# A change to a kernel

A Trainium2 kernel in raw Bass. Each change is traced through the code before it is run; then its result is given, and at the end why.

## The inputs

From the reference program:

~~~python
kernel_name = 'mk_macaron_d1_jaxref_r4_7d5bcb'
_drawn_inputs = setup_inputs
def setup_inputs(seed: int=0):
    np.random.seed(seed)
    _w = jnp.asarray
    def _L0_attn_setup():
        import jax, jax.numpy as jnp
        import numpy as np
        LOCAL_RADIUS = 127
        TOKENS_PER_BLOCK = 16
        NEG = -1000000000.0
        def _concat_3_blocks(x):
            p = jnp.pad(x, [(0, 0), (1, 1), (0, 0), (0, 0), (0, 0)])
            return jnp.concatenate([p[:, :-2], p[:, 1:-1], p[:, 2:]], axis=2)
        def _softmax_with_extra_logit(x, axis=-1):
            m = jnp.maximum(jax.lax.stop_gradient(x.max(axis, keepdims=True)), 0)
            unnorm = jnp.exp(x - m)
            denom = unnorm.sum(axis, keepdims=True) + jnp.exp(-m)
            return unnorm / denom
        key = jax.random.key(seed)
        ks = jax.random.split(key, 5)
        B, L, D, H, dh = (2, 1024, 256, 16, 64)
        return {'x': jax.random.normal(ks[0], (B, L, D), jnp.float32), 'Wq': jax.random.normal(ks[1], (D, H, dh), jnp.float32) * 0.02, 'Wk': jax.random.normal(ks[2], (D, H, dh), jnp.float32) * 0.02, 'Wv': jax.random.normal(ks[3], (D, H, dh), jnp.float32) * 0.02, 'Wo': jax.random.normal(ks[4], (H, dh, D), jnp.float32) * 0.02}
    _L0_attn_in = _L0_attn_setup()
    def _L0_ffn_setup():
        import jax, jax.numpy as jnp
        import numpy as np
        EPS = 1e-08
        def _ternary_linear(x, w):
            alpha = jnp.mean(jnp.abs(w))
            w_t = jnp.sign(w) * (jnp.abs(w) > 0.5 * alpha).astype(w.dtype)
            w_q = w + jax.lax.stop_gradient(w_t - w)
            d = x.shape[-1]
            rms = jnp.sqrt(jnp.sum(x * x, axis=-1, keepdims=True)) / jnp.sqrt(jnp.asarray(d, x.dtype))
            x_norm = x / (rms + EPS)
            return jnp.einsum('bsd,fd->bsf', x_norm, w_q)
        key = jax.random.key(seed)
        k1, k2, k3 = jax.random.split(key, 3)
        d_model, d_ff = (256, 1024)
        B, S = (4, 1024)
        x = jax.random.normal(k1, (B, S, d_model), dtype=jnp.float32)
        w_up = jax.random.normal(k2, (d_ff, d_model), dtype=jnp.float32) * 0.02
        w_down = jax.random.normal(k3, (d_model, d_ff), dtype=jnp.float32) * 0.02
        return {'x': x, 'w_up': w_up, 'w_down': w_down}
    _L0_ffn_in = _L0_ffn_setup()
    _d = {'L0_attn_x': _L0_attn_in['x'], 'L0_attn_Wq': _L0_attn_in['Wq'], 'L0_attn_Wk': _L0_attn_in['Wk'], 'L0_attn_Wv': _L0_attn_in['Wv'], 'L0_attn_Wo': _L0_attn_in['Wo'], 'L0_ffn_w_up': _L0_ffn_in['w_up'], 'L0_ffn_w_down': _L0_ffn_in['w_down']}
    _x0 = _d['L0_attn_x']
    _d['L0_attn_x'] = jax.random.normal(jax.random.fold_in(jax.random.key(seed), 1), (4, 2048, 256), dtype=_x0.dtype)
    del _x0
    return _d
def setup_inputs(seed=0):
    import zlib
    import numpy as np
    out = dict(_drawn_inputs(seed))
    spreads = {}
    factors = {'L0_attn_Wq': 2.959, 'L0_attn_Wk': 3.139}
    for name, (base, spread) in spreads.items():
        noise = np.random.default_rng([zlib.crc32(name.encode()), seed]).standard_normal(out[name].shape)
        drawn = base * np.exp(spread * noise) if base else spread * noise
        out[name] = jnp.asarray(drawn.astype(out[name].dtype))
    for name, factor in factors.items():
        out[name] = (out[name] * factor).astype(out[name].dtype)
    return out
~~~

## The kernel

This version passes the check below. Parts that the changes do not touch are left out, as marked.

~~~python
import concourse.bass as bass
import numpy as np
from concourse import mybir
from contextlib import ExitStack
F32 = mybir.dt.float32
# ... lines 6 to 11 stand in the diff
AX_XY = mybir.AxisListType.XY
RMAX = bass.bass_isa.ReduceOp.max
RADD = bass.bass_isa.ReduceOp.add
P = 128
D = 256
KD = D // P
FF = 1024
NF = FF // P
H, DH = 16, 64
HD = H * DH
NPAIR = H // 2
# ... lines 23 to 25 left out
TB = 4
TOK = TB * P
NTILE = NBLK // TB
GROUP = 16
GPB = P // GROUP
LN_EPS = 1e-5
RMS_EPS = 1e-8
# ... lines 33 to 38 stand in the diff
        def sb(name, shape, dt):
            return ctx.enter_context(nc.sbuf_tensor(name, shape, dt))
        self.x = sb("x_resident", [P, FRONT + NBLK + BEHIND, D], F32)
        self.w_up = sb("w_up_ternary_T", [P, KD, FF], F16)
        self.w_down = sb("w_down_ternary_T", [P, NF, D], F16)
# ... lines 44 to 50 stand in the diff
        self.qk_scale = sb("qk_scale", [P, 1], F32)
        self.neg_qk_scale = sb("neg_qk_scale", [P, 1], F32)
        self.vo_scale = sb("vo_scale", [P, 1], F32)
    def block(self, n):
        return self.x[:, FRONT + n, :] if isinstance(n, int) else self.x[:, bass.ds(n + FRONT, 1), :].rearrange("p a d -> p (a d)")
def prepare(nc, w, x_in, wq, wk, wv, wo, w_up, w_down):
    with ExitStack() as ctx:
        def sb(name, shape, dt):
            return ctx.enter_context(nc.sbuf_tensor(name, shape, dt))
        def sem(name):
            return ctx.enter_context(nc.semaphore(name))
# ... lines 62 to 64 left out
        tern_up = sb("tern_up", [P, NF, D], F16)
        tern_down = sb("tern_down", [P, KD, FF], F16)
        positive = sb("positive", [P, NF * D], F16)
# ... lines 68 to 75 left out
        turned = [ctx.enter_context(nc.psum_tensor(f"turned{i}", [P, 4, P], F16)) for i in range(2)]
        up_loaded, down_loaded, raw_loaded = sem("up_loaded"), sem("down_loaded"), [sem(f"raw_{n}_loaded") for n in "qkvo"]
        x_loaded = sem("first_x_loaded")
        pool_step, consts_ready = sem("pool_step"), sem("consts_ready")
# ... lines 80 to 100 left out
        def _(pool):
            for t in (w.ident32, w.ident16, w.mask):
                nc.gpsimd.memset(t[:], 0.0).then_inc(pool_step, 1)
            nc.gpsimd.memset(w.group16[:], 1.0).then_inc(pool_step, 1)
            pool.wait_ge(pool_step, 4)
            for t in (w.ident32, w.ident16):
                nc.gpsimd.affine_select(out=t[:], in_=t[:], compare_op=ALU.not_equal, fill=1.0, base=0,
                                        pattern=[[-1, P]], channel_multiplier=1).then_inc(consts_ready, 1)
            nc.gpsimd.affine_select(out=w.group16[:], in_=w.group16[:], compare_op=ALU.is_ge, fill=0.0,
                                    base=0, pattern=[[-GROUP, GPB]], channel_multiplier=1).then_inc(pool_step, 1)
            pool.wait_ge(pool_step, 5)
# ... lines 112 to 122 stand in the diff
            nc.gpsimd.partition_all_reduce(wmax_all[:], wmax[:], P, RMAX).then_inc(wmax_everywhere, 1)
        @block.vector
        def _(dve):
            steps = [0]
            def step(ins):
                steps[0] += 1
                ins.then_inc(dve_step, 1)
# ... lines 130 to 144 left out
            for n, (src, dst) in enumerate(((raw_up, tern_up), (raw_down, tern_down))):
# ... lines 146 to 148 left out
                nc.vector.scalar_tensor_tensor(out=flat_out, in0=flat_in, scalar=thr[:, n:n + 1], in1=positive[:],
                                               op0=ALU.is_gt, op1=ALU.subtract).then_inc(tern_ready, 1)
# ... lines 151 to 161 left out
            step(nc.vector.scalar_tensor_tensor(out=w.qk_scale[:], in0=pow2[:, 0:1], scalar=DH ** -0.5,
                                                in1=pow2[:, 1:2], op0=ALU.mult, op1=ALU.mult))
            nc.vector.tensor_scalar(w.neg_qk_scale[:], w.qk_scale[:], -1.0, None, ALU.mult)
            nc.vector.tensor_tensor(w.vo_scale[:], pow2[:, 2:3], pow2[:, 3:4], ALU.mult)
            for n, dst in enumerate([*w.wqkv, w.wo]):
                flat = dst[:].rearrange("p s a b -> p s (a b)")
                dve.wait_ge(high_ready, n + 1)
                nc.vector.scalar_tensor_tensor(out=flat[:, LO], in0=raw[n][:], scalar=inv2[:, n:n + 1],
# ... lines 170 to 176 stand in the diff
                    pe.wait_ge(turn_copied, n - 1)
                for j in range(4):
                    m = (4 * n + j) % 16
                    if n < 4:
                        k, f = divmod(m, NF)
                        src = tern_up[:, f, k * P:(k + 1) * P]
                    else:
                        f, k = divmod(m, KD)
                        src = tern_down[:, k, f * P:(f + 1) * P]
                    last = nc.tensor.transpose(turned[n % 2][:, j, :], src, w.ident16[:])
                last.then_inc(turn_done, 1)
        @block.scalar
        def _(act):
            up = w.w_up[:].rearrange("p k f -> p (k f)")
            down = w.w_down[:].rearrange("p f d -> p (f d)")
            for n in range(8):
                act.wait_ge(turn_done, n + 1)
                dst = (up if n < 4 else down)[:, (n % 4) * 512:(n % 4 + 1) * 512]
                nc.scalar.activation(dst, turned[n % 2][:].rearrange("p a b -> p (a b)"),
                                     ACT.Copy).then_inc(turn_copied, 1)
            act.wait_ge(inv2_ready, 1)
            for n, dst in enumerate([*w.wqkv, w.wo]):
                nc.scalar.activation(dst[:, HI].rearrange("p a b -> p (a b)"), raw[n][:], ACT.Copy,
                                     scale=inv2[:, n:n + 1]).then_inc(high_ready, 1)
def ffn_phase(nc, w, x_in=None, out=None):
    first = x_in is not None
    tag = "a" if first else "c"
    with ExitStack() as ctx:
        def sb(name, shape, dt):
            return ctx.enter_context(nc.sbuf_tensor(f"{name}_{tag}", shape, dt))
        def psum(name, shape, dt=F32):
            return ctx.enter_context(nc.psum_tensor(f"{name}_{tag}", shape, dt))
        def sem(name):
            return ctx.enter_context(nc.semaphore(f"{name}_{tag}"))
# ... lines 211 to 219 left out
        xt = [[sb(f"xT{s}{b}", [P, KD, TOK], F16) for b in range(2)] for s in "hl"]
        h = sb("h", [P, NF, TOK], F32)
        hs = [[sb(f"h{s}{b}", [P, NF, TOK], F16) for b in range(2)] for s in "hl"]
# ... lines 223 to 235 left out
        xn2s = [sb(f"x_normed2{s}", [P, TB, D], F16) for s in "hl"]
# ... lines 237 to 245 left out
        turned, xhi_ready, xlo_ready = sem("turned"), sem("xhi_ready"), sem("xlo_ready")
# ... lines 247 to 253 left out
        def separate(eng):
            eng.sem_inc(passed, 1)
        block = ctx.enter_context(nc.Block())
        def tiles(eng, step):
            step(0, 0)
            step(1, 1)
            with eng.Fori(1, NTILE // 2 - 1) as pair:
                step(pair * 2, 0)
                step(pair * 2 + 1, 1)
            for t in range(NTILE - 2, NTILE + (2 if first else 1)):
                step(t, t % 2)
# ... lines 265 to 267 left out
        def _(sp):
            if first:
                src = x_in.rearrange("b (n p) d -> p (b n) d", p=P)
                def load(t, b):
                    if not known(t) or t >= PRELOADED + 2:
                        sp.wait_ge(x_loaded[b], (t - b) * 8 - 16)
                        separate(sp)
# ... lines 275 to 282 left out
            if out is not None:
                dst = out.rearrange("b (n p) d -> p (b n) d", p=P)
                with sp.Fori(0, NTILE) as t:
                    sp.wait_ge(y_added, t * TB + TB)
                    separate(sp)
# ... lines 288 to 291 left out
        def _(pool):
# ... lines 293 to 299 left out
            def h_lo(t, b, c):
# ... lines 301 to 303 left out
                f = slice(2 * c, 2 * c + 2)
                nc.gpsimd.tensor_tensor(hs[LO][b][:, f], h[:, f], hs[HI][b][:, f],
                                        ALU.subtract).then_inc(hlo_ready, 1)
            def step(t, b):
                busy = not known(t) or t < NTILE
                earlier = first and (not known(t) or t >= 2)
                if known(t) and t == 0:
                    if first:
                        pool.sem_inc(xn2lo_ready, 1)
# ... lines 313 to 324 left out
                if earlier:
                    pool.wait_ge(xn2hi_ready, t - 1)
                    pool.wait_ge(g_done, t - 1)
                    nc.gpsimd.tensor_tensor(xn2s[LO][:], xn2[:], xn2s[HI][:], ALU.subtract).then_inc(xn2lo_ready, 1)
# ... lines 329 to 331 left out
            tiles(pool, step)
        @block.vector
        def _(dve):
            count = {"base": 0, "n": 0}
            def step_of(ins):
                count["n"] += 1
                ins.then_inc(dve_step, 1)
                dve.wait_ge(dve_step, count["base"] + count["n"])
            def normalise_begin(t, b):
                if first and (not known(t) or t >= PRELOADED):
                    dve.wait_ge(x_loaded[b], (t - b) * 8)
                    separate(dve)
# ... lines 344 to 346 left out
                separate(dve)
# ... lines 348 to 354 left out
            def normalise_end(t):
# ... lines 356 to 360 left out
                if not known(t) or t >= 1:
                    dve.wait_ge(turned, t * 2)
# ... lines 363 to 365 left out
            def x_lo(t, b):
                for k in range(KD):
                    dve.wait_ge(xhi_ready, t * 2 + k + 1)
                    nc.vector.tensor_tensor(xt[LO][b][:, k], xT_ps[:, k], xt[HI][b][:, k],
# ... lines 370 to 394 left out
            def second_begin(t):
                dve.wait_ge(y_added, t * TB + TB)
                separate(dve)
# ... lines 398 to 400 left out
                separate(dve)
# ... lines 402 to 411 left out
            def g_split(t):
                dve.wait_ge(g_done, t + 2)
                at = (slice(t * TB * GPB, (t + 1) * TB * GPB) if known(t) else bass.ds(t * (TB * GPB), TB * GPB))
                step_of(nc.vector.tensor_copy(w.g[:, :, HI, at], g_ps[:]))
                nc.vector.tensor_tensor(w.g[:, :, LO, at], g_ps[:], w.g[:, :, HI, at],
                                        ALU.subtract).then_inc(g_copied, 1)
            def step(t, b):
# ... lines 419 to 422 left out
                if known(t) and t == 0:
                    if first:
                        dve.sem_inc(g_copied, 1)
# ... lines 426 to 457 left out
            with dve.Fori(1, NTILE // 2 - 1) as pair:
                count["base"], count["n"] = (pair - 1) * per_round + before, 0
# ... lines 460 to 462 left out
            count["base"], count["n"] = before + per_round * (NTILE // 2 - 2), 0
# ... lines 464 to 466 left out
        def _(pe):
            def turn(t):
                for k in range(KD):
# ... lines 470 to 475 left out
                    last.then_inc(turned, 1)
            def up(t, b, pair):
                if pair == 0:
                    pe.wait_ge(xlo_ready, t * 2 + 2)
                for f in (2 * pair, 2 * pair + 1):
# ... lines 481 to 483 left out
                    for k in range(KD):
                        for s in (HI, LO):
# ... lines 486 to 496 left out
            def down(t, b, c):
# ... lines 498 to 500 left out
                for f in range(NF):
                    if c == 0 and f % 2 == 0:
                        pe.wait_ge(hlo_ready, t * 4 + f // 2 + 1)
                    for s in (HI, LO):
# ... lines 505 to 508 left out
            def side(t):
                pe.wait_ge(xn2lo_ready, t + 2)
                pe.wait_ge(g_copied, t + 1)
                for k in range(KD):
                    for c in range(TB):
                        for s in (HI, LO):
                            last = nc.tensor.matmul(g_ps[:, k, c * GPB:(c + 1) * GPB],
                                                    xn2s[s][:, c, k * P:(k + 1) * P], w.group16[:],
                                                    start=(s == HI), stop=(s == LO))
                last.then_inc(g_done, 1)
            def step(t, b):
                if known(t) and t == 0:
                    if first:
                        pe.sem_inc(g_done, 1)
# ... lines 523 to 535 left out
            tiles(pe, step)
        @block.scalar
        def _(act):
            def x_hi(t, b):
                for k in range(KD):
                    act.wait_ge(turned, t * 2 + k + 1)
                    if not known(t) or t >= 2:
                        act.wait_ge(up_done, (t - 1) * NF)
                    nc.scalar.activation(xt[HI][b][:, k], xT_ps[:, k], ACT.Copy).then_inc(xhi_ready, 1)
            def hidden(t, b, pair):
# ... lines 546 to 550 left out
                both = slice(2 * pair, 2 * pair + 2)
# ... lines 552 to 554 left out
                nc.scalar.activation(hs[HI][b][:, both], h[:, both], ACT.Copy).then_inc(hhi_ready, 1)
# ... lines 556 to 558 left out
            def step(t, b):
                if known(t) and t == 0:
                    x_hi(0, 0)
                for pair in range(4):
# ... lines 563 to 566 left out
                    if pair == 1 and first and (not known(t) or t >= 2):
                        act.wait_ge(xn2_ready, (t - 1) * TB)
                        act.wait_ge(g_done, t - 1)
                        nc.scalar.activation(xn2s[HI][:], xn2[:], ACT.Copy).then_inc(xn2hi_ready, 1)
            tiles(act, step)
def attention_phase(nc, w):
    V1, Q0, XTR, Q1, K0, YT1, K1, OUTP, YT0, V0 = PLAIN = range(10)
    SK0, SK1, SV0, SV1 = range(10, 14)
    FIRST_ORDER = [SK1, V1, Q0, XTR, Q1, SV1, K0, YT1, K1, OUTP, YT0, V0]
    LAST_ORDER = [V1, Q0, XTR, Q1, K0, YT1, K1, OUTP, SK0, YT0, V0, SV0]
# ... lines 577 to 581 left out
    LAST_SIDE = {13: SK0, 15: SV0}
    TURNS = (XTR, YT1, YT0)
    KEYS, QUERIES, VALUES = (K0, K1, SK0, SK1), (Q0, Q1), (V0, V1, SV0, SV1)
    SECOND = (K1, Q1, V1, SK1, SV1, YT1)
    N_PIECES = {k: 1 if k in TURNS else 4 if k == OUTP else 2 for k in range(14)}
    NI = len(PLAIN)
    RING = 4
    SIDE = RING
    U = RING * H
# ... lines 591 to 597 stand in the diff
    PRE_ITEMS = len(PRE)
    PRE_KEYS = sum(kind in KEYS for kind in PRE_ORDER)
    with ExitStack() as ctx:
        def sb(name, shape, dt):
            return ctx.enter_context(nc.sbuf_tensor(name, shape, dt))
        def psum(name, shape, dt=F32):
            return ctx.enter_context(nc.psum_tensor(name, shape, dt))
        def sem(name):
            return ctx.enter_context(nc.semaphore(name))
        stats = sb("b_stats", [P, 6], F32)
        mv = sb("b_mean_var", [P, 2], F32)
        var_eps = sb("b_var_eps", [P, 1], F32)
        minus_half = sb("b_minus_half", [P, 1], F32)
        rstd = sb("b_rstd", [P, 1], F32)
        xn = sb("b_x_normed", [P, D], F32)
        xt = [sb(f"b_xT{n}", [P, KD, 2, P], F16) for n in range(2)]
        staged = sb("staged", [P, 2, HD], F16)
# ... lines 615 to 622 stand in the diff
        extra = sb("extra_logit", [P, 2, H], F32)
        denom = sb("denominator", [P, H // 2], F32)
        rden = sb("inv_denominator", [P, H // 2], F32)
        y = [sb(f"y{n}", [P, HD // 2], F32) for n in range(2)]
        yt = sb("yT_parts", [P, 2, NPAIR, P], F16)
        score_ps = [psum(f"score_ps{n}", [P, 4 * P]) for n in range(2)]
        turn_ps = [psum(f"turn_ps{n}", [P, 4 * P]) for n in range(2)]
        y_ps = [psum(f"y_ps{n}", [P, HD // 2]) for n in range(2)]
        item_ps = [psum(f"item_ps{n}", [P, 4 * P]) for n in range(2)]
        class Events:
            def __init__(self, name, ahead=0):
                self.sem, self.ahead = sem(name), ahead
            def wait(self, eng, n):
# ... lines 636 to 646 stand in the diff
        item_done = sem("item_done")
        hi_done = sem("hi_done")
        lo_done = sem("lo_done")
        var_done, rstd_done, xn_done = sem("b_var_done"), sem("b_rstd_done"), sem("b_xn_done")
        k_copied, q_copied = sem("k_copied"), sem("q_copied")
        dve_step, cleared, half_set = sem("b_dve_step"), sem("b_cleared"), sem("half_set")
        y_cleared = sem("y_cleared")
        passed = sem("b_passed")
        block = ctx.enter_context(nc.Block())
        def separate(eng):
            eng.sem_inc(passed, 1)
        class At:
            def __init__(self, b, i):
                self.first, self.last = (isinstance(i, int) and i == 0), (isinstance(i, int) and i == ROUNDS - 1)
                self.round = b * ROUNDS + i
                self.heads = self.round * U
                self.halves = self.round * (2 * RING)
                self.blocks = self.round * RING
                sides = b * 4 + (0 if self.first else 2)
                self.items = self.round * (NI * RING) + (sides + PRE_ITEMS)
                self.his = self.round * ((NI - 1) * RING) + (sides + PRE_ITEMS)
                self.keys = self.round * (2 * RING) + (b * 2 + (PRE_KEYS if self.first else PRE_KEYS + 1))
                self.orders = [PLAIN] * RING
                if self.first:
                    self.orders = [FIRST_ORDER] + [PLAIN] * (RING - 1)
                if self.last:
                    self.orders = [PLAIN] * (RING - 1) + [LAST_ORDER]
# ... lines 674 to 686 left out
            def place(self, j, kind):
# ... lines 688 to 695 left out
        class End(At):
            def __init__(self):
                self.first = self.last = False
                self.heads, self.halves, self.blocks = NBLK * H, NBLK * 2, NBLK
                self.items = PRE_ITEMS + 4 * BATCH + NI * NBLK
                self.his = PRE_ITEMS + 4 * BATCH + (NI - 1) * NBLK
# ... lines 702 to 706 left out
        def side_item(at, j, h):
            if at.first and j == 0:
                return FIRST_SIDE.get(h)
            if at.last and j == RING - 1:
                return LAST_SIDE.get(h)
# ... lines 712 to 715 left out
        def due(at, u):
            j, h = divmod(u, H)
            if u == 0:
                return [] if at.first else [(-1, k) for _, k in finished(at, -1, H - 1)]
            return finished(at, j, h - 1) if h else finished(at, j - 1, H - 1)
        def due_late(at, u):
            return finished(at, RING - 1, H - 1) if at.last and u == U - 1 else []
        def batches(eng, body):
            with eng.Fori(0, BATCH) as b:
                body(At(b, 0), b)
# ... lines 726 to 744 stand in the diff
        def _(sp):
            def copy_keys(slot, c):
                cols = slice(512 * c, 512 * c + 512)
                for parity in range(2):
                    for part in range(2):
                        rows, to = slice(64 * parity, 64 * parity + 64), slice(64 * part, 64 * part + 64)
                        sp.dma_start(kr[to, slot, :, parity, cols], staged[rows, :, cols]).then_inc(k_copied, 16)
            def copy_queries(which, c):
                cols = slice(512 * c, 512 * c + 512)
                for parity in range(2):
                    for part in range(2):
                        rows, to = slice(64 * parity, 64 * parity + 64), slice(64 * part, 64 * part + 64)
                        sp.dma_start(qs[to, which, parity, cols], staged[rows, part, cols]).then_inc(q_copied, 16)
            keys = queries = 0
            for index, (kind, n) in enumerate(PRE):
                if kind in KEYS:
# ... lines 761 to 763 left out
                    copy_keys(SIDE if kind == SK0 else n, int(kind in SECOND))
# ... lines 765 to 771 left out
            def keys_item(at, j, kind, slot, copied):
                sp.wait_ge(lo_done, at.item(j, kind) + 1)
                separate(sp)
                sp.wait_ge(k_copied, copied * DUPS)
                separate(sp)
                copy_keys(slot, int(kind in SECOND))
            def body(at, b):
                for j in range(RING):
                    scores_done.wait(sp, at.heads + H * j - 1)
                    separate(sp)
                    copied = at.keys_before(j)
                    for kind in at.orders[j]:
                        if kind in QUERIES:
                            c = int(kind in SECOND)
                            sp.wait_ge(lo_done, at.item(j, kind) + 1)
                            separate(sp)
                            sp.wait_ge(q_copied, ((at.blocks + j + 1) * 2 + c) * DUPS)
                            separate(sp)
                            copy_queries((j + 1) % 2, c)
                        elif kind in (K0, K1):
                            keys_item(at, j, kind, (j + 2) % RING, copied)
                            copied = copied + 1
                        elif kind in (SK0, SK1):
                            if kind == SK0:
                                scores_done.wait(sp, at.heads + H * j + H // 2 - 1)
                                separate(sp)
                            keys_item(at, j, kind, SIDE, copied)
# ... lines 799 to 802 left out
        @block.gpsimd
        def _(pool):
            nc.gpsimd.memset(minus_half[:], -0.5).then_inc(half_set, 1)
            pool.wait_ge(half_set, 1)
            def inverse_deviation(n):
                pool.wait_ge(var_done, n + 1)
                nc.gpsimd.tensor_tensor(rstd[:], var_eps[:], minus_half[:], ALU.pow).then_inc(rstd_done, 1)
# ... lines 810 to 826 stand in the diff
        @block.tensor
        def _(pe):
            def parts(out, left, right, tiles, n):
                for k in tiles:
                    for m, (a, b) in enumerate(((HI, HI), (HI, LO), (LO, HI))):
                        last = nc.tensor.matmul(out, left(k, a), right(k, b), start=(k == 0 and m == 0),
                                                stop=(k == n - 1 and m == 2))
                return last
            def bank_free(index, gap):
                pe.wait_ge(lo_done, index - (gap - 1))
            def project(kind, bank, source, pieces=(0, 1)):
                c = int(kind in SECOND)
                if kind not in VALUES:
                    wt = w.wqkv[1 if kind in KEYS else 0]
                    for r in range(4):
                        if r // 2 in pieces:
                            cols = slice((4 * c + r) * P, (4 * c + r + 1) * P)
                            last = parts(bank[:, r * P:(r + 1) * P], lambda k, s: wt[:, s, k, cols], source, range(KD), KD)
                else:
                    cols = slice(512 * c, 512 * c + 512)
                    last = parts(bank[:], source, lambda k, s: w.wqkv[2][:, s, k, cols], pieces, KD)
# ... lines 848 to 854 left out
            def turn_y(h, e):
                bank = y_ps[h]
                y_done.wait(pe, e)
# ... lines 858 to 870 left out
            def scores(at, u):
                j, h = divmod(u, H)
                pair, parity = divmod(h, 2)
                max_done.wait(pe, at.heads + u - 2)
                if h == 0:
                    pe.wait_ge(k_copied, at.keys_before(j) * DUPS)
                    pe.wait_ge(q_copied, (at.blocks + j + 1) * 2 * DUPS)
                if h == H // 2 and at.first and j == 0:
                    pe.wait_ge(k_copied, (at.keys_before(j) + 1) * DUPS)
# ... lines 880 to 889 stand in the diff
                        last = nc.tensor.matmul(out[:, t * P:(t + n) * P], q, kr[:, slot:slot + n, part, parity, cols],
                                                start=not started, stop=(not todo and part == LO),
                                                skip_group_check=True)
                        started = True
# ... lines 894 to 900 stand in the diff
            def values(at, v):
                j, h = divmod(v, H)
                if h == 0:
                    pe.wait_ge(lo_done, at.item(j, V1) + 1)
                if h == H // 2:
# ... lines 906 to 915 stand in the diff
                return lambda k, s: w.g[:, k, s, bass.ts(b, P)]
            def block_item(at, b, j, kind, pieces):
                index = at.item(j, kind)
                bank, gap = at.place(j, kind)
                if kind == XTR:
                    y_done.wait(pe, at.halves + 2 * j - 1)
                    turn_x(bank, at.blocks + j + 2)
# ... lines 923 to 934 left out
                elif kind in (SK0, SV0):
# ... lines 936 to 942 left out
            for index, (kind, n) in enumerate(PRE):
# ... lines 944 to 950 left out
                project(kind, pre_bank(index), side_source(0) if kind in (SK0, SV0) else block_source(n))
            def body(at, b):
                for u in range(U):
                    j, h = divmod(u, H)
                    turn_probs(at, u - TURN_LAG)
# ... lines 956 to 960 left out
                        if kind not in TURNS:
                            block_item(at, b, j, kind, (piece,))
                    if h == XTR_SLOT:
                        block_item(at, b, j, XTR, (0,))
                    if side in (SK0, SV0, SV1):
                        block_item(at, b, j, side, (0, 1))
                    values(at, u - PV_LAG)
# ... lines 968 to 974 stand in the diff
            pe.sem_inc(scores_done.sem, 1)
            batches(pe, body)
            end = End()
            turn_probs(end, -2)
            values(end, -3)
            turn_probs(end, -1)
            values(end, -2)
            values(end, -1)
            turn_y(1, end.halves - 1)
            pe.wait_ge(lo_done, end.items)
            project_out(item_ps[0], end.items)
        def destination(kind, part, xt_parity, slot):
# ... lines 987 to 991 left out
            if kind in VALUES:
                return vr[:, slot, part, 512 * c:512 * c + 512]
# ... lines 994 to 998 left out
        def ring_slot(j, kind):
            return SIDE if kind in (SK0, SK1, SV0, SV1) else (j + (1 if kind == V1 else 2)) % RING
        @block.scalar
        def _(act):
            def high(kind, index, bank, xt_parity, slot, waits=()):
                act.wait_ge(item_done, index + 1)
                for s, n in waits:
                    act.wait_ge(s, n)
                dst, src = destination(kind, HI, xt_parity, slot), result(kind, bank)
                nc.scalar.activation(dst, src, ACT.Copy).then_inc(hi_done, 1)
# ... lines 1009 to 1021 stand in the diff
                    return
                copied = at.keys_before(j) if j >= 0 else 0
                starts = at.first and j == 0
                waits = []
                if kind == Q0:
                    waits = [(k_copied, (copied if starts else copied - 1) * DUPS)]
                if kind == SK1:
# ... lines 1029 to 1031 left out
                if kind in (K0, K1):
                    waits = [(q_copied, ((at.blocks + j + 1) * 2 + 1 + (kind == K1)) * DUPS)]
                if kind == SK0:
                    waits = [(k_copied, (copied + 1) * DUPS)]
                if kind == V0:
                    waits = [(pv_done.sem, at.heads + H * j + pv_done.ahead)]
                if kind == SV0:
                    waits = [(pv_done.sem, at.heads + (H * j + H // 2) + pv_done.ahead)]
# ... lines 1040 to 1066 stand in the diff
        def _(dve):
            count = {"base": 0, "n": 0}
            def step(ins):
                count["n"] += 1
                ins.then_inc(dve_step, 1)
                dve.wait_ge(dve_step, count["base"] + count["n"])
            def low(kind, hi_index, bank, xt_parity, slot):
                dve.wait_ge(hi_done, hi_index + 1)
                dst, hi = (destination(kind, part, xt_parity, slot) for part in (LO, HI))
                src = result(kind, bank)
# ... lines 1077 to 1083 stand in the diff
                dve.wait_ge(item_done, index + 1)
                nc.vector.scalar_tensor_tensor(out=w.block(n), in0=bank[:, 0:D], scalar=w.vo_scale[:],
                                               in1=w.block(n), op0=ALU.mult, op1=ALU.add).then_inc(lo_done, 1)
            def statistics(n):
                step(nc.vector.bn_stats(stats[:], w.block(n)))
                separate(dve)
                step(nc.vector.bn_aggr(mv[:], stats[:]))
# ... lines 1091 to 1097 left out
            def normalise_y(at, v, items_before):
                j, h = divmod(v, H)
                eight = slice(h - 7, h + 1)
                extra_done.wait(dve, at.halves + 2 * j + half(v))
                step(nc.vector.tensor_tensor(denom[:], sums[:, j % 2, eight], extra[:, j % 2, eight], ALU.add))
                step(nc.vector.reciprocal(rden[:], denom[:]))
                pv_done.wait(dve, at.heads + v)
                dve.wait_ge(item_done, items_before)
                nc.vector.tensor_tensor(y[half(v)][:].rearrange("p (h e) -> p h e", h=8),
                                        y_ps[half(v)][:].rearrange("p (h e) -> p h e", h=8),
                                        rden[:].unsqueeze(2).broadcast_to([P, 8, DH]),
# ... lines 1109 to 1112 left out
            for index, (kind, n) in enumerate(PRE):
                low(kind, index, pre_bank(index), n % 2, SIDE if kind == SV0 else n)
# ... lines 1115 to 1117 left out
            def item(at, j, kind):
                if kind == OUTP:
                    add_out(at.item(j, kind), at.blocks + j - 1, at.place(j, kind)[0])
                else:
                    low(kind, at.hi(j, kind), at.place(j, kind)[0], j % 2, ring_slot(j, kind))
            before = count["n"]
            PER_ROUND = RING * (2 + 2 * 2)
            def body(at, b):
# ... lines 1126 to 1141 stand in the diff
                    if h == NORM_SLOT:
                        normalise_x(at.blocks + j + 3, at.item(j, XTR) + 1)
                    if h in (3, 11):
                        normalise_y(at, u - 4, at.before(j))
# ... lines 1146 to 1152 stand in the diff
            batches(dve, body)
            end = End()
            count["base"], count["n"] = before + PER_ROUND * BATCH * ROUNDS, 0
            turned_low(end, -2)
            turned_low(end, -1)
            normalise_y(end, -1, end.items)
            low(YT1, end.his, y_ps[1], 0, 0)
            add_out(end.items + 1, NBLK - 1, item_ps[0])
# ... lines 1161 to 1183 left out
~~~

## The check

Each version is built for the chip and then run in the instruction-level simulator with its race detector on. The run must end, and the outputs must be finite and agree with the reference within bounds. A version can fail by a data race, a semaphore race, a deadlock, NaN or inf, wrong values, a read of memory that it has not written, or a refusal by the build. The simulator fills memory that was never written with NaN and refuses most reads of bytes that still belong to an earlier tile.

## Change 1, to the kernel above

~~~diff
--- before.py
+++ after.py
@@ -6,6 +6,7 @@
 F16 = mybir.dt.float16
 BF16 = mybir.dt.bfloat16
 I32 = mybir.dt.int32
+U16 = mybir.dt.uint16
 ALU = mybir.AluOpType
 ACT = mybir.ActivationFunctionType
 AX_X = mybir.AxisListType.X
@@ -33,6 +34,7 @@
 NEG = -1.0e30
 FRONT, BEHIND = 1, 3
 HI, LO = 0, 1
+INNER, FIRST, LAST = 0, 1, 2
 PRELOADED = 2
 class Persistent:
     def __init__(self, nc, ctx):
@@ -44,7 +46,7 @@
         self.wqkv = [sb(f"w{n}_split", [P, 2, KD, HD], F16) for n in "qkv"]
         self.wo = sb("wo_split", [P, 2, NPAIR, D], F16)
         self.g = sb("side_sums_T", [P, KD, 2, (BATCH + 1) * P], F16)
-        self.mask = sb("mask", [P, 4 * P], BF16)
+        self.mask = sb("mask", [P, 3, 3 * P], BF16)
         self.ident32 = sb("ident32", [P, P], F32)
         self.ident16 = sb("ident16", [P, P], F16)
         self.group16 = sb("group_one_hot", [P, GPB], F16)
@@ -112,11 +114,10 @@
             nc.gpsimd.affine_select(out=w.group16[:], in_=w.group16[:], compare_op=ALU.is_ge, fill=0.0,
                                     base=GROUP - 1, pattern=[[GROUP, GPB]],
                                     channel_multiplier=-1).then_inc(consts_ready, 1)
-            left, right = w.mask[:, 0:P], w.mask[:, 3 * P:4 * P]
-            nc.gpsimd.affine_select(out=left, in_=left, compare_op=ALU.is_gt, fill=NEG,
-                                    base=0, pattern=[[1, P]], channel_multiplier=-1).then_inc(consts_ready, 1)
-            nc.gpsimd.affine_select(out=right, in_=right, compare_op=ALU.is_gt, fill=NEG,
-                                    base=0, pattern=[[-1, P]], channel_multiplier=1).then_inc(consts_ready, 1)
+            for place, compare, sign in ((INNER, ALU.not_equal, 1), (FIRST, ALU.is_gt, 1), (LAST, ALU.is_gt, -1)):
+                outer = w.mask[:, place, 0:P]
+                nc.gpsimd.affine_select(out=outer, in_=outer, compare_op=compare, fill=NEG, base=0,
+                                        pattern=[[-sign, P]], channel_multiplier=sign).then_inc(consts_ready, 1)
             pool.wait_ge(absum_ready, 2)
             nc.gpsimd.partition_all_reduce(absum_all[:], absum[:], P, RADD).then_inc(absum_everywhere, 1)
             pool.wait_ge(wmax_ready, 4)
@@ -170,7 +171,7 @@
                                                in1=flat[:, HI], op0=ALU.mult, op1=ALU.subtract)
         @block.tensor
         def _(pe):
-            pe.wait_ge(consts_ready, 5)
+            pe.wait_ge(consts_ready, 6)
             for n in range(8):
                 pe.wait_ge(tern_ready, 1 + n // 4)
                 if n >= 2:
@@ -591,7 +592,7 @@
     ROUNDS = BLK_PER_BATCH // RING
     DUPS = 4 * 16
     STATS_SLOT, NORM_SLOT = 12, 13
-    TURN_LAG, PV_LAG = 2, 3
+    EXP_LAG, TURN_LAG, PV_LAG = 1, 2, 3
     PRE = [(XTR, 0), (K0, 0), (K1, 0), (XTR, 1), (V0, 0), (V1, 0), (K0, 1), (K1, 1), (V0, 1), (Q0, 0), (Q1, 0),
            (SV0, 0), (SK0, 0)]
     PRE_ORDER = [kind for kind, _ in PRE]
@@ -615,8 +616,8 @@
         qs = sb("q_stacked", [P, 2, 2, HD], F16)
         kr = sb("k_twice", [P, RING + 1, 2, 2, HD], F16)
         vr = sb("v_parts", [P, RING + 1, 2, HD], F16)
-        probs = [sb(f"probs{n}", [P, 4 * P], F32) for n in range(2)]
-        pt = [sb(f"probsT{n}", [P, 2, 4 * P], F16) for n in range(2)]
+        probs = [sb(f"probs{n}", [P, 3 * P], F32) for n in range(2)]
+        pt = [sb(f"probsT{n}", [P, 2, 5 * P], F16) for n in range(2)]
         score_max = sb("score_max", [P, 2, H], F32)
         bias = sb("exp_bias", [P, 2, H], F32)
         sums = sb("prob_sums", [P, 2, H], F32)
@@ -636,11 +637,13 @@
                 eng.wait_ge(self.sem, n + 1 + self.ahead)
         scores_done = Events("scores_done", 1)
         max_done = Events("max_done", 2)
-        bias_done = Events("bias_done")
+        bias_done = Events("bias_done", 1)
         exp_done = Events("exp_done", 2)
         turned = Events("b_turned", TURN_LAG)
         pthi_done = Events("pthi_done", TURN_LAG)
         ptlo_done = Events("ptlo_done", TURN_LAG + 2)
+        merged = Events("merged")
+        parted = Events("parted", TURN_LAG + 1)
         pv_done = Events("pv_done", PV_LAG + 2)
         extra_done = Events("extra_done", 1)
         y_done = Events("y_done", 2)
@@ -726,19 +729,27 @@
                 with eng.Fori(1, ROUNDS - 1) as i:
                     body(At(b, i), b)
                 body(At(b, ROUNDS - 1), b)
-        LEFT, MIDDLE, OWN, RIGHT = range(4)
-        def tiles(at, v):
+        OUTER, MIDDLE, OWN, LEFT, RIGHT = range(5)
+        BEYOND = 3
+        merged_cols = slice(0, 3 * P)
+        def place_of(at, v):
             j = v // H
             if at.first and j == 0:
-                return range(MIDDLE, RIGHT + 1)
+                return FIRST
             if (at.last and j == RING - 1) or (at.first and j < 0) or isinstance(at, End):
-                return range(LEFT, OWN + 1)
-            return range(LEFT, RIGHT + 1)
-        def columns(at, v):
-            t = tiles(at, v)
-            return slice(t[0] * P, (t[-1] + 1) * P)
-        def slot_of_tile(j, t):
-            return {LEFT: (j - 1) % RING, MIDDLE: SIDE, OWN: j % RING, RIGHT: (j + 1) % RING}[t]
+                return LAST
+            return INNER
+        def score_tiles(at, v):
+            j, place = v // H, place_of(at, v)
+            left, right = (j - 1) % RING, (j + 1) % RING
+            tiles = [(OUTER, right if place == FIRST else left), (MIDDLE, SIDE), (OWN, j % RING)]
+            return tiles + ([(BEYOND, right)] if place == INNER else [])
+        def value_tiles(at, v):
+            j, place = v // H, place_of(at, v)
+            left, right = (j - 1) % RING, (j + 1) % RING
+            inner = [(MIDDLE, SIDE), (OWN, j % RING)]
+            return inner + ([(LEFT, left), (RIGHT, right)] if place == INNER
+                            else [(OUTER, right if place == FIRST else left)])
         def half(v):
             return (v % H) // (H // 2)
         @block.sync
@@ -810,17 +821,33 @@
             def body(at, b):
                 for u in range(U):
                     j, h = divmod(u, H)
+                    part_outer(at, u - TURN_LAG)
                     max_done.wait(pool, at.heads + u)
                     nc.gpsimd.tensor_tensor(bias[:, j % 2, h:h + 1], score_max[:, j % 2, h:h + 1],
                                             w.neg_qk_scale[:], ALU.mult).then_inc(bias_done.sem, 1)
                     if h == STATS_SLOT:
                         inverse_deviation(at.blocks + j + 3)
+            def part_outer(at, v):
+                if place_of(at, v) != INNER:
+                    pool.sem_inc(parted.sem, 1)
+                    return
+                ptlo_done.wait(pool, at.heads + v)
+                pv_done.wait(pool, at.heads + v - 2)
+                separate(pool)
+                for t, sign in ((LEFT, 1), (RIGHT, -1)):
+                    last = nc.gpsimd.affine_select(out=pt[v % 2][:, :, t * P:(t + 1) * P], in_=pt[v % 2][:, :, 0:P],
+                                                   compare_op=ALU.is_gt, fill=0.0, base=0,
+                                                   pattern=[[0, 2], [-sign, P]], channel_multiplier=sign)
+                last.then_inc(parted.sem, 1)
+            pool.sem_inc(parted.sem, 1)
+            pool.sem_inc(bias_done.sem, 1)
             inverse_deviation(0)
             nc.gpsimd.memset(vr[:, 2:], 0.0).then_inc(cleared, 1)
             inverse_deviation(1)
             for t in (*probs, *pt, yt):
                 nc.gpsimd.memset(t[:], 0.0).then_inc(cleared, 1)
             nc.gpsimd.memset(sums[:], 1.0).then_inc(cleared, 1)
+            nc.gpsimd.memset(bias[:], 0.0).then_inc(cleared, 1)
             nc.gpsimd.memset(extra[:], 1.0).then_inc(cleared, 1)
             inverse_deviation(2)
             batches(pool, body)
@@ -880,10 +907,10 @@
                 out = score_ps[u % 2]
                 cols = slice(pair * P, (pair + 1) * P)
                 q = qs[:, j % 2, parity, cols]
-                todo, started = list(tiles(at, u)), False
+                todo, started = score_tiles(at, u), False
                 while todo:
-                    t, slot, n = todo[0], slot_of_tile(j, todo[0]), 1
-                    while n < len(todo) and slot_of_tile(j, todo[n]) == slot + n:
+                    (t, slot), n = todo[0], 1
+                    while n < len(todo) and todo[n][1] == slot + n:
                         n += 1
                     todo = todo[n:]
                     for part in (HI, LO):
@@ -894,7 +921,7 @@
                 last.then_inc(scores_done.sem, 1)
             def turn_probs(at, v):
                 exp_done.wait(pe, at.heads + v)
-                for t in tiles(at, v):
+                for t in (OUTER, MIDDLE, OWN):
                     last = nc.tensor.transpose(turn_ps[v % 2][:, t * P:(t + 1) * P],
                                                probs[v % 2][:, t * P:(t + 1) * P], w.ident32[:])
                 last.then_inc(turned.sem, 1)
@@ -906,10 +933,12 @@
                     pe.wait_ge(lo_done, at.item(j, YT1) + 1)
                 ptlo_done.wait(pe, at.heads + v)
                 out = y_ps[half(v)][:, (h % 8) * DH:(h % 8 + 1) * DH]
-                passes = [(t, a, b) for t in tiles(at, v) for a, b in ((HI, HI), (HI, LO), (LO, HI))]
-                for n, (t, a, b) in enumerate(passes):
+                passes = [(t, slot, a, b) for t, slot in value_tiles(at, v) for a, b in ((HI, HI), (HI, LO), (LO, HI))]
+                for n, (t, slot, a, b) in enumerate(passes):
+                    if (t, a, b) == (LEFT, HI, HI):
+                        parted.wait(pe, at.heads + v)
                     last = nc.tensor.matmul(out, pt[v % 2][:, a, t * P:(t + 1) * P],
-                                            vr[:, slot_of_tile(j, t), b, h * DH:(h + 1) * DH],
+                                            vr[:, slot, b, h * DH:(h + 1) * DH],
                                             start=(n == 0), stop=(n == len(passes) - 1))
                 last.then_inc(pv_done.sem, 1)
             def side_source(b):
@@ -968,7 +997,7 @@
                     for kind, piece in PIECES[h]:
                         if kind in (YT0, YT1):
                             block_item(at, b, j, kind, (piece,))
-            pe.wait_ge(cleared, 8)
+            pe.wait_ge(cleared, 9)
             pe.wait_ge(y_cleared, 1)
             pe.wait_ge(lo_done, PRE_ITEMS)
             pe.sem_inc(pv_done.sem, 2)
@@ -1009,13 +1038,12 @@
             def turned_high(at, v):
                 turned.wait(act, at.heads + v)
                 pv_done.wait(act, at.heads + v - 2)
-                cols = columns(at, v)
-                nc.scalar.activation(pt[v % 2][:, HI, cols], turn_ps[v % 2][:, cols], ACT.Copy).then_inc(pthi_done.sem, 1)
+                nc.scalar.activation(pt[v % 2][:, HI, merged_cols], turn_ps[v % 2][:, merged_cols], ACT.Copy).then_inc(pthi_done.sem, 1)
             for index, (kind, n) in enumerate(PRE):
                 waits = {(K0, 1): [(k_copied, DUPS)], (K1, 1): [(k_copied, 2 * DUPS)],
                          (Q0, 0): [(k_copied, 3 * DUPS)], (Q1, 0): [(k_copied, 4 * DUPS)],
                          (SK0, 0): [(q_copied, DUPS)],
-                         (SV0, 0): [(cleared, 8)]}.get((kind, n), [])
+                         (SV0, 0): [(cleared, 9)]}.get((kind, n), [])
                 high(kind, index, pre_bank(index), n % 2, SIDE if kind == SV0 else n, waits)
             def item(at, j, kind):
                 if kind == OUTP:
@@ -1040,27 +1068,29 @@
                 if kind == SV1:
                     waits = [(pv_done.sem, at.heads + pv_done.ahead)]
                 high(kind, at.item(j, kind), at.place(j, kind)[0], j % 2, ring_slot(j, kind), waits)
+            def exponentials(at, v):
+                j, h = divmod(v, H)
+                bias_done.wait(act, at.heads + v)
+                head = probs[v % 2][:]
+                nc.scalar.activation(head, head, ACT.Exp, bias=bias[:, j % 2, h:h + 1],
+                                     scale=w.qk_scale[:], accum_out=sums[:, j % 2, h:h + 1]).then_inc(exp_done.sem, 1)
+                if h % 8 == 7:
+                    eight = slice(h - 7, h + 1)
+                    nc.scalar.activation(extra[:, j % 2, eight], bias[:, j % 2, eight],
+                                         ACT.Exp).then_inc(extra_done.sem, 1)
             def body(at, b):
                 for u in range(U):
-                    j, h = divmod(u, H)
                     turned_high(at, u - TURN_LAG)
+                    exponentials(at, u - EXP_LAG)
                     for n, kind in due(at, u):
                         item(at, n, kind)
-                    bias_done.wait(act, at.heads + u)
-                    head = probs[u % 2][:, columns(at, u)]
-                    nc.scalar.activation(head, head, ACT.Exp, bias=bias[:, j % 2, h:h + 1],
-                                         scale=w.qk_scale[:], accum_out=sums[:, j % 2, h:h + 1]).then_inc(exp_done.sem, 1)
-                    if h % 8 == 7:
-                        eight = slice(h - 7, h + 1)
-                        nc.scalar.activation(extra[:, j % 2, eight], bias[:, j % 2, eight],
-                                             ACT.Exp).then_inc(extra_done.sem, 1)
                     for n, kind in due_late(at, u):
                         item(at, n, kind)
-            act.sem_inc(exp_done.sem, exp_done.ahead)
-            act.sem_inc(extra_done.sem, extra_done.ahead)
+            act.sem_inc(exp_done.sem, 1)
             batches(act, body)
             end = End()
             turned_high(end, -2)
+            exponentials(end, -1)
             turned_high(end, -1)
             high(YT1, end.items, y_ps[1], 0, 0)
         @block.vector
@@ -1077,7 +1107,7 @@
                 nc.vector.tensor_tensor(dst, src, hi, ALU.subtract).then_inc(lo_done, 1)
             def turned_low(at, v):
                 pthi_done.wait(dve, at.heads + v)
-                cols = columns(at, v)
+                cols = merged_cols
                 nc.vector.tensor_tensor(pt[v % 2][:, LO, cols], turn_ps[v % 2][:, cols], pt[v % 2][:, HI, cols],
                                         ALU.subtract).then_inc(ptlo_done.sem, 1)
             def add_out(index, n, bank):
@@ -1126,16 +1156,25 @@
                 count["base"], count["n"] = at.round * PER_ROUND + before, 0
                 for u in range(U):
                     j, h = divmod(u, H)
+                    late = list(due(at, u))
+                    turned.wait(dve, at.heads + u - 2)
                     scores_done.wait(dve, at.heads + u)
-                    turned.wait(dve, at.heads + u - 2)
+                    place = place_of(at, u)
+                    if place == INNER:
+                        separate(dve)
+                        nc.vector.copy_predicated(score_ps[u % 2][:, 0:P], w.mask[:, LAST, 0:P].bitcast(U16),
+                                                  score_ps[u % 2][:, BEYOND * P:(BEYOND + 1) * P]
+                                                  ).then_inc(merged.sem, 1)
+                    else:
+                        dve.sem_inc(merged.sem, 1)
+                    turned_low(at, u - TURN_LAG)
+                    merged.wait(dve, at.heads + u)
                     separate(dve)
-                    cols = columns(at, u)
-                    nc.vector.tensor_tensor_reduce(out=probs[u % 2][:, cols], in0=score_ps[u % 2][:, cols],
-                                                   in1=w.mask[:, cols],
+                    nc.vector.tensor_tensor_reduce(out=probs[u % 2][:], in0=score_ps[u % 2][:, merged_cols],
+                                                   in1=w.mask[:, place, :],
                                                    scale=1.0, scalar=0.0, op0=ALU.add, op1=ALU.max,
                                                    accum_out=score_max[:, j % 2, h:h + 1]).then_inc(max_done.sem, 1)
-                    turned_low(at, u - TURN_LAG)
-                    for n, kind in due(at, u):
+                    for n, kind in late:
                         item(at, n, kind)
                     if h == STATS_SLOT:
                         statistics(at.blocks + j + 3)
@@ -1146,7 +1185,7 @@
                     for n, kind in due_late(at, u):
                         item(at, n, kind)
                 assert count["n"] == PER_ROUND
-            dve.wait_ge(cleared, 8)
+            dve.wait_ge(cleared, 9)
             dve.sem_inc(max_done.sem, max_done.ahead)
             dve.sem_inc(ptlo_done.sem, 2)
             dve.sem_inc(y_done.sem, 1)
~~~

### Trace

1. The hunks in order.
   - U16 and the places INNER, FIRST, LAST are added. The mask becomes [P,3,3P] BF16, built by three selects instead of two, and PE waits for consts_ready 6.
   - probs shrinks to 3P and pt grows to 5P. EXP_LAG is added, bias_done gets ahead 1, and the semaphores merged and parted are new.
   - Tile tables are rewritten. Pool gains part_outer, a bias memset and two initial increments.
   - PE scores, turns and values use the new tiles. cleared goes from 8 to 9.
   - ACT runs the exponential one head later.
   - DVE gains copy_predicated on score_ps and moves turned_low ahead of the reduce.

2. Space per partition. The mask goes from 1024 to 2304 bytes, probs loses 2*512, and pt gains 2*2*128*2*2 = 2048. In attention that nets 2304 bytes; in the other phases only 1280 are added. The total cannot be formed because buffers are left out.

3. Mask values. The memset covers the whole mask and pool_step 4 orders it.
   - INNER keeps p-f != 0, so only the diagonal is NEG.
   - FIRST keeps p-f > 0, which is the right neighbour within distance 127.
   - LAST keeps f-p > 0, the left neighbour.
   - The increments are 2 identities + 1 group + 3 = 6, which matches `pe.wait_ge(consts_ready, 6)`.

4. Is the merge the right way round? `copy_predicated(score_ps[..0:P], w.mask[:, LAST, 0:P].bitcast(U16), ...BEYOND...)` copies where the LAST bits are nonzero, so where f <= p. Those take the right neighbour and the rest keep the left. The diagonal is then NEG by INNER. The values are right.
   Legality: one input is in PSUM (the data) and the mask is in SBUF. The output is fp32 in PSUM, a 4-byte dtype. The Trainium skill's PSUM page limits a VectorE instruction to one PSUM tensor input, and that holds. It does not state a mask dtype rule for this form.

5. Score runs.
   - j=0 FIRST: slots 1, 4, 0 are three single runs.
   - j=0 INNER: (0,3),(1,4) run together, then (2,0),(3,1).
   - j=1 INNER: 0, then 4, then 1 and 2 together.
   - j=3 INNER: 2, 4, 3, 0 are singles. j=3 LAST: 2, 4, 3.
   Tile and slot advance together in each run, and the widest output ends at 4P, one 2 KiB bank. Only the first matmul starts, so later columns find clear bits and overwrite.

6. place_of at the edges. In a first round v<0 gives LAST, the end of the preceding batch. In a middle round v<0 gives INNER. End gives LAST. In batch 0 the dummy heads -3..-1 use vr slots 2, 4, 3, all inside `memset(vr[:, 2:], 0.0)`. FIRST values use OUTER with slot 1, the same slot the scores used.

7. DVE order for head u: turned(u-2), scores_done(u), the merge, turned_low(u-2), merged.wait, the reduce.
   - merged has ahead 0, so wait(u) needs u+1, and each head adds one. The wait closes every head before the next increment, so the mixed sem_inc and then_inc cannot overtake.
   - probs[u%2] is free after turned(u-2). score_ps[u%2] is rewritten only after max_done(u), which follows merge and reduce.
   - Could turned_low before the reduce deadlock? It needs pthi(u-2), which ACT gives at the head of its iteration u, before exponentials(u-1). That needs bias(u-1), from the preceding DVE iteration. No cycle forms in the printed lines.

8. The exponential at -1. ACT reads probs[1] and bias[:,1,15]. Both are memset, and ACT has passed `(SV0, 0): [(cleared, 9)]`. The memsets count vr 1, probs, pt and yt 5, sums 1, bias 1, extra 1 = 9.
   - bias_done.wait(-1) needs 1, and Pool adds 1. bias(u) brings it to u+2, as wait(u) asks.
   - exp_done: the initial 1 serves v=-2, and exponentials(-1) makes 2, as wait(-1) asks.
   - extra_done: v=-1 has h=15, so one increment replaces the removed initial one, and normalise_y(-1) needs 1. After v=7 it is 2, as wait(0) asks.
   - End runs exponentials(-1) for head 1023 between the two turned_high calls.

9. Parting. pt is key by query. LEFT keeps p-f > 0, key above query; RIGHT keeps the opposite. `pattern=[[0, 2], [-sign, P]]` covers both parts, and the operands are in SBUF, so Pool may take them. ptlo_done(v) implies the HI write too, since DVE waited for pthi. pv_done(v-2) frees tiles 3 and 4. ACT's rewrite of pt for v+2 waits pv_done(v), and PE waits parted(v) before its LEFT pass, so Pool's reads are done.

10. parted counts. The initial 1 plus one per v from -2 gives v+4 after head v, and wait(v) asks n+1+3 = v+4. PE reaches values(v) in iteration v+3 and Pool supplies it in v+2, which needs only ptlo(v) and pv(v-2). No cycle.

11. Can another increment meet that wait? At the last INNER head (block 14, h=15) the count comes from the RIGHT select. The next head is LAST: `pool.sem_inc(parted.sem, 1)` with no wait on the select. Between them stand max_done.wait and the bias instruction, and max_done(v+2) does not depend on the selects. The skill's PSUM page says an increment on a sequencer instruction can fire while an engine instruction is in flight. On hardware, PE's wait for v+4 could therefore be met by the wrong increment, once per batch. FIRST to INNER is safe, because the select's increment comes later. The printed lines do not show whether the simulator takes Pool's sem_inc in stream order. A bias instruction also separates the two, and DVE's reduce runs between ptlo(v) and that increment, giving the selects some time.

12. Transposes cover tiles 0..2 for every head, so turned_high and turned_low read only written columns. The softmax sum covers 3P, and NEG columns become 0.

13. Weighing. Values, counts, first heads and tail agree. The one weak place is the parted increment at INNER to LAST, a semaphore race if sem_inc may overtake the select; it is possible, not certain. The riskiest new access is PE's read of the LEFT and RIGHT tiles, closed for all ordinary heads by `parted.wait(pe, at.heads + v)`. The forecast is a pass, with a semaphore race as the main alternative.

Verdict before the run: it passes the check (chance of passing: 62 in 100).

### Result

The version failed with a semaphore race.

~~~text
SemaphoreRace: Pool (I-5123) increments semaphore 158:parted from 243 to 244 and is not ordered after PE (I-12426)'s wait for it >= 242, which can be met by Pool (I-5111) (incremented it to 242) and also by this update: on hardware the wait may pass after either.
~~~

## Trying a fix

Step 11 found this INNER-to-LAST fault. Pool I-5123, 243 to 244, is head 240's `sem_inc`; I-5111 is head 238's RIGHT select, for which PE I-12426 waits at 242. Head 239's 243 is equally exposed. Pool must wait for its earlier `parted` increments first.

~~~diff
--- before.py
+++ after.py
@@ -830,4 +830,5 @@
             def part_outer(at, v):
                 if place_of(at, v) != INNER:
+                    parted.wait(pool, at.heads + v - 1)
                     pool.sem_inc(parted.sem, 1)
                     return
~~~

The wait before head v's `sem_inc` asks v+3, exactly all earlier increments, so Pool's 244 follows those that PE counted to 242 or 243. Head -2 needs 1, supplied initially. The selects depend on nothing later in Pool, so no deadlock forms, and counts and space stay unchanged. A hidden race in the later exponential or the merge is the main remaining risk; a pass is likely. Chance of passing: 80 in 100.

The patched version passed the check.

The run confirms that ordering the bare increments after Pool's earlier ones satisfies the check; the patched version was not run on a chip. The patch cures the fault. It gives up one overlap in each batch: in batch 0, Pool's `bias` instruction for head 242 can no longer be issued while the select of head 239 is in flight. At FIRST and LAST heads other than the first LAST head of each batch, the wait asks only for increments already made. The bare `merged` increment needs no such mend, since DVE waits after every head.

## Why change 1 failed

The deciding rule is in the Trainium skill's PSUM page: a sequencer increment may fire while engine work is in flight. An increment that a wait did not count, if it is large enough to stand in for one that it counted, is safe only behind that wait or behind the increments that it counted. Before the change `parted` did not exist, and DVE's `ptlo_done` covered every tile that PE read. By that rule a chip can be harmed: PE may read LEFT and RIGHT tiles not yet written. How often is not run.

The trace in hindsight. Step 11 found the mechanism and then let it go. It called the bias instruction and the DVE reduce something "giving the selects some time"; time is not an order. It also left open whether the simulator takes `sem_inc` in stream order, although the PSUM rule it had just cited denies that order on hardware, and the message judges by hardware.

The non-INNER branch has only `pool.sem_inc(parted.sem, 1)` and `return`, and the nearest earlier waits do not depend on the last selects. That sufficed to forecast a semaphore race. Step 11 took the nearest wait, that of head 239; the wait of head 238 is open as well, so its "once per batch" is too few. The patched version closes both with one wait. For the same reason two claims fail at the last two INNER heads of a batch: step 9's "so Pool's reads are done" and step 13's "closed for all ordinary heads". There a bare increment can stand in for a select's, and PE's wait then proves nothing about that select.

Step 2 has a false sum that did not bear on the result: one more P of columns in `pt` is 2 buffers * 2 parts * 128 * 2 bytes = 1024 bytes, not 2048, so attention nets 1280 bytes, not 2304.

Step 10's counts hold, but totals do not show which increment meets a wait. Step 7 had asked exactly that of `merged`. Step 13 then ranked the fault below a pass as merely possible.

To carry over. When a branch replaces an engine instruction's increment with a bare `sem_inc` on the same semaphore, check that the issuing queue has waited for the earlier engine increments, has made an explicit drain after them, or has waited for the consumer's pass of the earlier waits; a compute instruction in between orders nothing by itself.
